# A change to a kernel

A Trainium2 kernel in raw Bass. Each change is traced through the code before it is run; then its result is given, and at the end why.

## The inputs

From the reference program:

~~~python
kernel_name = 'mk_flamingo_gated_d2_seqx_r8_593f73'
~~~

The reference program's inputs, by name, type and shape:

~~~text
x: float32 [16, 128, 128]
ctx_1024: float32 [16, 77, 128]
fside_BxS2_0: float32 [16, 77]
g_xattn: float32 [2]
g_ffn: float32 [2]
L0_xattn_W_out: float32 [128, 128]
L0_xattn_b_out: float32 [128]
L0_ffn_expert_sel: float32 [16, 128]
L0_ffn_keys: float32 [16, 128, 32]
L0_ffn_values: float32 [16, 32, 128]
L0_ffn_route_scale: float32 [1]
L1_xattn_Wq: float32 [128, 1024]
L1_xattn_Wk: float32 [128, 1024]
L1_xattn_Wv: float32 [128, 1024]
L1_xattn_Wo: float32 [1024, 128]
L1_ffn_Wg: float32 [8, 128]
L1_ffn_W1: float32 [8, 128, 512]
L1_ffn_b1: float32 [8, 512]
L1_ffn_W2: float32 [8, 512, 128]
L1_ffn_b2: float32 [8, 128]
~~~

## The kernel

This version passes the check below. Parts that the changes do not touch are left out, as marked.

~~~python
from collections import namedtuple
from contextlib import ExitStack
import numpy as np
import concourse.bass as bass
from concourse import mybir
ALU = mybir.AluOpType
ACT = mybir.ActivationFunctionType
AX = mybir.AxisListType
F32 = mybir.dt.float32
F32R = mybir.dt.float32r
BF16 = mybir.dt.bfloat16
U32 = mybir.dt.uint32
P = 128
EPS = 1e-5
BIG = float(1 << 20)
def gated_layers_kernel(nc, t, out):
    NB, NQ, D = t["x"].shape[1], t["x"].shape[0], t["x"].shape[2]
    NK = t["ind"].shape[0]
    NH = t["wqT"].shape[0] * t["wqT"].shape[1] // 64
    HD = 64
    NE0 = t["selT"].shape[1]
    H0 = t["keys"].shape[1]
    ES = H0 // NE0
    TOPK0 = 4
    NE = t["wgT"].shape[1]
    HID = t["w1"].shape[2]
    MC = HID // P
    T = NB * NQ
    CAP = int(round(2 * T * 1.05 / NE))
    ST = -(-CAP // P)
    TAIL = CAP - (ST - 1) * P
    HALF = CAP // 2
    RW = D + 4
    HCUT = [0, 5, 10, 16]
    GB = 4
    GN = GB * NK
    assert NQ == D == P and NH == 16 and CAP % 2 == 0
    ctx = ExitStack()
    with ctx:
        def sb(name, shape, dt=F32):
            return ctx.enter_context(nc.sbuf_tensor(name, shape, dt))
        def sem(name):
            return ctx.enter_context(nc.semaphore(name))
        x_sb = sb("x_sb", [P, NB, D])
        res = sb("res", [P, NB, D])
        G = sb("G", [P, NB, NH * NK])
        ctxT = sb("ctxT", [P, NB * NK])
        ctx_split = sb("ctx_split", [P, 2, NB * NK], F32R)
        wv_hi = sb("wv_hi", [P, NH * HD], F32R)
        wv_lo = sb("wv_lo", [P, NH * HD], F32R)
        m_hi = sb("m_hi", [P, NH * P], F32R)
        m_lo = sb("m_lo", [P, NH * P], F32R)
        stage = sb("stage", [P, 4, NH * HD])
# ... lines 54 to 56 left out
        vals = sb("vals", [P, H0 // P, D])
        wo = sb("wo", [P, NH * HD // P, D])
# ... lines 59 to 62 left out
        gates = sb("gates", [P, 5])
        tg = sb("tg", [P, 4])
        valg = sb("valg", [P, 1])
        ident = sb("ident", [P, P])
        ones_bf = sb("ones_bf", [P, P], BF16)
        before = sb("before", [P, P], BF16)
# ... lines 69 to 131 left out
        def over_g(n):
            a = cut[0]
            cut[0] += n
            assert cut[0] <= NB * NH * NK
            return g_flat[:, a:a + n]
# ... lines 137 to 142 left out
        YS = ((0, 2), (2, ST - 1), (ST - 1, ST))
# ... lines 144 to 147 left out
        banks = [ctx.enter_context(nc.psum_tensor(f"bank{n}", [P, 512], F32)) for n in range(8)]
        B0, B1, B2, B3, B4, B5, B6, B7 = banks
        slots_dram = nc.dram_tensor("slots", [NE * CAP, RW], F32, kind="Internal").ap()
        names = """ld_m ld_ctx ld_gates ld_wv ld_x ld_w ld_b2 consts tanh_ready xb_ready m_mm m_hi_ready m_lo_ready
        ctx_split wv_hi_ready wv_split g_mm g_act g_dve scaled
        st0 st1 st2 st3 mv0 mv1 mv2 mv3 ve0 ve1 ve2 ve3 rs0 rs1 rs2 rs3 xn0 xn1 xn2 xn3
        xn0_t xn1_t xn2_t xn3_t xnT0 xnT1 xnT2 xnT3
        ctA_ready s0_mm nm0_ready p0_ready v0_mm v0_ready ri0_ready p0_t p0T_ready o0_mm x1_ready
# ... lines 156 to 164 left out
        S = namedtuple("Semaphores", names)(*[sem(n) for n in names])
        block = ctx.enter_context(nc.Block())
        LAG = 5
        Batches = namedtuple("Batches", "i l n0 n1 n2 n3 n4")
        def at(eng, s, n):
            if not isinstance(n, int) or n > 0:
                eng.wait_ge(s, n)
        def own_wait(eng):
            eng.wait_ge(S.consts, 1)
        def pipeline(eng, step):
            def batches(i):
                if not isinstance(i, int):
                    return Batches(i, *[i - k for k in range(LAG + 1)])
                return Batches(i, *[i - k if 0 <= i - k < NB else None for k in range(LAG + 1)])
            for i in range(LAG + 1):
                step(batches(i))
            with eng.Fori(LAG + 2, NB + 1) as i:
                step(batches(i - 1))
            for i in range(NB, NB + LAG):
                step(batches(i))
        def bank_read(pe, n, *readings):
            for s, per, nth, place, ago in readings:
                b = n.i - 1 - place - ago
                if not isinstance(b, int) or 0 <= b < NB:
                    pe.wait_ge(s, per * b + nth)
                    return
        def cols(n, w):
            return bass.ds(n * w, w) if not isinstance(n, int) else slice(n * w, n * w + w)
        def one(n):
            return bass.ds(n, 1) if not isinstance(n, int) else slice(n, n + 1)
        def row_of(tensor, n):
            return tensor[:, one(n), :].rearrange("p o d -> p (o d)")
        @block.sync
        def _(sp):
            sp.dma_start(stage[:, 0, :], t["wqT"].rearrange("p m d -> p (m d)")).then_inc(S.ld_m, 16)
            sp.dma_start(stage[:, 1, :], t["wkT"].rearrange("p m d -> p (m d)")).then_inc(S.ld_m, 16)
            sp.dma_start(ctxT[:, :], t["ctxT"]).then_inc(S.ld_ctx, 16)
            sp.dma_start(x_sb[:, :, :], t["x"]).then_inc(S.ld_x, 16)
            for g, at_g in ((t["g_xattn"], 0), (t["g_ffn"], 2), (t["rscale"], 4)):
                n = g.shape[1]
                sp.dma_start(gates[:, at_g:at_g + n], g.broadcast_to([P, n])).then_inc(S.ld_gates, 16)
            sp.dma_start(bout[:, :], t["bout"].broadcast_to([P, D])).then_inc(S.ld_gates, 16)
            sp.dma_start(stage[:, 2, :], t["wv"]).then_inc(S.ld_wv, 16)
# ... lines 208 to 219 left out
            def step(n):
                if n.n0 is not None:
                    at(sp, S.s0_mm, n.n0)
                    at(sp, S.v0_mm, n.n0)
                    sp.dma_start(ctA[:, :], t["ctxT"][:, cols(n.n0, NK)]).then_inc(S.ctA_ready, 16)
                if n.n2 is not None:
                    at(sp, S.v1_mm, 2 * n.n2)
                    sp.dma_start(ctD[:, :, :].bitcast(F32), ctx_split[:, :, cols(n.n2, NK)].bitcast(F32)).then_inc(S.ctD_ready, 16)
                if n.n4 is not None:
                    sp.wait_ge(S.x3_ready, n.n4 + 1)
                    sp.dma_start(out[cols(n.n4, P), :], row_of(res, n.n4)).then_inc(S.out_rows, 16)
            sp.wait_ge(S.ctx_split, 2)
            pipeline(sp, step)
            def load(e, n):
                at(sp, S.xeT_mm, e - 1)
                at(sp, S.tok_conv, e - 1)
                if isinstance(e, int):
                    lo = slice(e * CAP, e * CAP + (ST - 1) * P)
                    hi = slice(e * CAP + (ST - 1) * P, (e + 1) * CAP)
                else:
                    lo = bass.ds(e * CAP, (ST - 1) * P)
                    hi = bass.ds(e * CAP + (ST - 1) * P, TAIL)
                sp.dma_start(xe[n][:, 0:ST - 1, :],
                             slots_dram[lo, :].rearrange("(s p) c -> p s c", p=P)).then_inc((S.xe_load0, S.xe_load1)[n], 16)
                sp.dma_start(xe[n][0:TAIL, ST - 1, :], slots_dram[hi, :]).then_inc((S.xe_load0, S.xe_load1)[n], 16)
            def weights(e, n):
                at(sp, S.y_mm, 3 * (e - 1))
                sp.dma_start(w1_sb[n], t["w1"][one(e), :, :].rearrange("o p h -> p (o h)")).then_inc((S.w_load0, S.w_load1)[n], 16)
                sp.dma_start(w2_sb[n], t["w2"][one(e), :, :, :].rearrange("o p m d -> p (o m) d")).then_inc((S.w_load0, S.w_load1)[n], 16)
# ... lines 249 to 265 left out
        def _(pool):
# ... lines 267 to 283 left out
            pool.affine_select(out=before[:, :], in_=ones_bf[:, :], compare_op=ALU.is_gt, fill=0.0, base=0,
                               pattern=[[1, P]], channel_multiplier=-1).then_inc(S.consts, 1)
            pool.wait_ge(S.tanh_ready, 1)
            pool.tensor_scalar(bout[:, :], bout[:, :], tg[:, 0:1], None, ALU.mult).then_inc(S.xb_ready, 1)
            pool.wait_ge(S.xb_ready, 1)
            pool.wait_ge(S.ld_x, 16)
            pool.tensor_tensor(res[:, :, :], x_sb[:, :, :], bout[:, None, :].broadcast_to([P, NB, D]),
                               ALU.add).then_inc(S.xb_ready, 1)
            pool.wait_ge(S.mv0, 1)
            pool.tensor_tensor(ve0[:, :], mv0[:, :, 1], eps[:, :].broadcast_to([P, NB]), ALU.add).then_inc(S.ve0, 1)
            pool.wait_ge(S.ve0, 1)
            pool.tensor_tensor(rs0[:, :], ve0[:, :], mhalf[:, :].broadcast_to([P, NB]), ALU.pow).then_inc(S.rs0, 1)
            pool.tensor_tensor(valg[:, :], tg[:, 2:3], gates[:, 4:5], ALU.mult).then_inc(S.scaled, 1)
            pool.wait_ge(S.scaled, 1)
            pool.wait_ge(S.ld_w, 16 * 8)
            pool.tensor_scalar(vals[:, :, :], vals[:, :, :], valg[:, :], None, ALU.mult).then_inc(S.scaled, 1)
            pool.wait_ge(S.ld_wv, 16)
            pool.tensor_copy(wv_hi[:, :], stage[:, 2, :]).then_inc(S.wv_hi_ready, 1)
            pool.wait_ge(S.wv_hi_ready, 1)
            pool.tensor_tensor(wv_lo[:, :], stage[:, 2, :], wv_hi[:, :].bitcast(F32), ALU.subtract).then_inc(S.wv_split, 1)
            pool.tensor_scalar(wo[:, :, :], wo[:, :, :], tg[:, 1:2], None, ALU.mult).then_inc(S.scaled, 1)
            def rstd(k, n):
                at(pool, [S.xn0, S.xn1, S.xn2, S.xn3][k], n)
                pool.wait_ge([S.ve0, S.ve1, S.ve2, S.ve3][k], n + 1)
                pool.tensor_tensor(rs[k][:, :], ve[k][:, :], mhalf[:, :], ALU.pow).then_inc([S.rs0, S.rs1, S.rs2, S.rs3][k], 1)
            def var_eps(k, n):
                pool.wait_ge([S.mv0, S.mv1, S.mv2, S.mv3][k], n + 1)
                pool.tensor_tensor(ve[k][:, :], mv[k][:, 1:2], eps[:, :], ALU.add).then_inc([S.ve0, S.ve1, S.ve2, S.ve3][k], 1)
            def step(n):
                if n.n2 is not None:
                    at(pool, S.v1_ready, 2 * n.n2)
                    pool.tensor_copy(indD[:, :], ind[:, one(n.n2)]).then_inc(S.indD_ready, 1)
                if n.n1 is not None:
                    var_eps(2, n.n1)
                if n.n4 is not None:
                    at(pool, S.sc0_done, 16 * n.n4)
                    at(pool, S.sc1_done, 16 * n.n4)
                    pool.tensor_copy(rows[:, :, D:D + 1], token[:, one(n.n4)][:, None, :].broadcast_to([P, 2, 1])).then_inc(S.tok_ready, 1)
                if n.n1 is not None:
                    rstd(2, n.n1)
                if n.n2 is not None:
                    pool.wait_ge(S.ri1_ready, n.n2 + 1)
                    at(pool, S.p1_t, 4 * n.n2)
                    pool.tensor_tensor(p1n[:, :, :], p1[:, :, :], ri1[:, :, None].broadcast_to([P, NH, NK]),
                                       ALU.mult).then_inc(S.p1n_ready, 1)
                if n.n0 is not None:
                    var_eps(1, n.n0)
                    rstd(1, n.n0)
                if n.n4 is not None:
                    k = 1 + n.n4
                    pool.wait_ge(S.pos_ready, k)
                    pool.wait_ge(S.carry_ready, k)
                    at(pool, S.sidx_ready, n.n4)
                    pool.tensor_tensor(slot[:, :, :], pos[:, :, :], sgn[:, :, :], ALU.mult).then_inc(S.slot_a, 1)
                    pool.wait_ge(S.slot_a, k + 1)
                    pool.tensor_tensor(pos[:, 1, :], pos[:, 1, :], carry[:, 0, :], ALU.add).then_inc(S.slot_c, 1)
                    pool.tensor_tensor(slot[:, :, :], slot[:, :, :], slot0[:, :, :], ALU.add).then_inc(S.slot_b, 1)
                    own_wait(pool)
                    pool.wait_ge(S.slot_c, k)
                    pool.tensor_scalar(over[:, :, :], pos[:, :, :], float(CAP), BIG, ALU.is_ge, ALU.mult).then_inc(S.slot_d, 1)
                    pool.wait_ge(S.slot_b, k)
                    pool.wait_ge(S.slot_d, k)
                    pool.tensor_tensor(slot[:, :, :], slot[:, :, :], over[:, :, :], ALU.add).then_inc(S.slot_e, 1)
                    pool.wait_ge(S.slot_e, k)
                    pool.tensor_tensor(slot[:, :, :], slot[:, :, :], oh[:, :, :], ALU.mult).then_inc(S.slot_f, 1)
                    own_wait(pool)
                    pool.wait_ge(S.sidx_ready, k)
                    pool.wait_ge(S.cw_ready, k)
                    pool.wait_ge(S.tok_ready, k)
                    if isinstance(n.n4, int) and n.n4 == 0:
                        pool.wait_ge(S.init_rows, 32 * NE)
                    for c, done in ((0, S.sc0_done), (1, S.sc1_done)):
                        pool.indirect_dma_start(slots_dram, bass.IndirectOffsetOnAxis(ap=sidx[:, c:c + 1], axis=0),
                                                rows[:, c, :], None, bounds_check=NE * CAP - 1,
                                                oob_is_err=False).then_inc(done, 16)
                if n.n3 is not None:
                    var_eps(3, n.n3)
                    rstd(3, n.n3)
# ... lines 362 to 364 left out
            def bias(e, n):
                at(pool, S.h_ready, 2 * MC * (e - 1))
                pool.tensor_copy(b1e[n][:, :], b1[:, cols(e, MC)]).then_inc(S.b1_ready, 1)
# ... lines 368 to 392 left out
        def _(pe):
# ... lines 394 to 401 left out
            pe.wait_ge(S.m_lo_ready, 8)
            pe.wait_ge(S.ctx_split, 2)
            def g_group(g):
                for h in range(NH):
                    k = NH // 2 * g + h // 2
                    at(pe, S.g_act if h % 2 == 0 else S.g_dve, k - 3)
                    c = cols(g, GN)
                    w = slice(P * h, P * h + P)
                    dst = banks[h % 8][:, 0:GN]
                    pe.matmul(dst, m_hi[:, w], ctx_split[:, 0, c], start=True, stop=False)
                    pe.matmul(dst, m_hi[:, w], ctx_split[:, 1, c], start=False, stop=False)
                    pe.matmul(dst, m_lo[:, w], ctx_split[:, 0, c], start=False, stop=True).then_inc(S.g_mm, 1)
            g_group(0)
            with pe.Fori(1, NB // GB) as g:
                g_group(g)
            pe.wait_ge(S.g_act, NB // GB * NH // 2)
            pe.wait_ge(S.g_dve, NB // GB * NH // 2)
            pe.wait_ge(S.scaled, 3)
            pe.wait_ge(S.wv_split, 1)
            pe.wait_ge(S.consts, 1)
            pe.wait_ge(S.ld_w, 16 * 8)
            def context(bank, heads):
                for h in heads:
                    mm = pe.matmul(bank[HD * (h % 2):HD * (h % 2) + HD, P * (h // 2 % 4):P * (h // 2 % 4) + P],
                                   v1[:, HD * h:HD * h + HD], p1T[:, P * h:P * h + P], start=True, stop=True)
                return mm
            def values(j, bank):
                c = slice(512 * j, 512 * j + 512)
                pe.matmul(bank[0:NK, :], ctD[:, 0, :], wv_hi[:, c], start=True, stop=False)
                pe.matmul(bank[0:NK, :], ctD[:, 0, :], wv_lo[:, c], start=False, stop=False)
                pe.matmul(bank[0:NK, :], ctD[:, 1, :], wv_hi[:, c], start=False, stop=True).then_inc(S.v1_mm, 1)
            def scores(j, n, bank):
                a, b = HCUT[j] * NK, HCUT[j + 1] * NK
                pe.matmul(bank[:, 0:b - a], xnT[2][:, :], row_of(G, n)[:, a:b], start=True, stop=True).then_inc(S.s1_mm, 1)
            def probs_t(j, bank):
                for h in range(4 * j, 4 * j + 4):
                    mm = pe.transpose(bank[0:NK, P * (h % 4):P * (h % 4) + P], p1n[:, h, :], ident[:, :])
                mm.then_inc(S.p1_t, 1)
            def step(n):
                if n.n0 is not None:
                    pe.wait_ge(S.xn0, n.n0 + 1)
                    at(pe, S.hw_ready, n.n0)
                    pe.transpose(B1[:, 0:P], xn[0][:, :], ident[:, :]).then_inc(S.xn0_t, 1)
                if n.n3 is not None:
                    pe.wait_ge(S.v1_ready, 2 * n.n3 + 2)
                    pe.wait_ge(S.p1T_act, 2 * n.n3 + 2)
                    context(B5, range(8, 12))
                if n.n0 is not None:
                    pe.wait_ge(S.ctA_ready, 16 * n.n0 + 16)
                    at(pe, S.x2_ready, n.n0)
                    pe.matmul(B0[0:NK, 0:D], ctA[:, :], woutT[:, :], start=True, stop=True).then_inc(S.v0_mm, 1)
                    pe.wait_ge(S.xnT0, n.n0 + 1)
                    pe.matmul(B1[:, 0:NK], xnT[0][:, :], ctA[:, :], start=True, stop=True).then_inc(S.s0_mm, 1)
                if n.n2 is not None:
                    pe.wait_ge(S.ctD_ready, 16 * n.n2 + 16)
                    bank_read(pe, n, (S.x3_ready, 1, 1, 3, 1), (S.p1_exp, 3, 1, 1, 1), (S.v1_ready, 2, 1, 2, 1))
                    values(0, B2)
# ... lines 459 to 462 left out
                if n.n0 is not None:
                    pe.wait_ge(S.v0_ready, n.n0 + 1)
                    pe.wait_ge(S.p0_ready, n.n0 + 1)
                    pe.transpose(B0[0:NK, 0:P], p0[:, :], ident[:, :]).then_inc(S.p0_t, 1)
                if n.n3 is not None:
                    pe.wait_ge(S.p1T_dve, 2 * n.n3 + 2)
                    context(B5, range(12, 16)).then_inc(S.pv_mm, 1)
                if n.n4 is not None:
                    pe.wait_ge(S.xnT3, n.n4 + 1)
                    pe.matmul(B3[:, 0:NE], xnT[3][:, :], wgT[:, :], start=True, stop=True).then_inc(S.rg_mm, 1)
                if n.n0 is not None:
                    pe.wait_ge(S.p0T_ready, n.n0 + 1)
                    pe.matmul(B0[:, 0:D], p0T[:, :], v0[:, :], start=True, stop=True).then_inc(S.o0_mm, 1)
                if n.n1 is not None:
                    pe.wait_ge(S.xn2, n.n1 + 1)
                    bank_read(pe, n, (S.p0_ready, 1, 1, 0, 0), (S.hw_ready, 1, 1, 0, 1), (S.carry_ready, 1, 1, 4, 1),
                              (S.xnT2, 1, 1, 1, 1))
# ... lines 480 to 483 left out
                if n.n1 is not None:
                    pe.wait_ge(S.xnT2, n.n1 + 1)
                    bank_read(pe, n, (S.v1_ready, 2, 1, 2, 0), (S.x3_ready, 1, 1, 3, 1), (S.p1_exp, 3, 1, 1, 1))
                    scores(0, n.n1, B2)
# ... lines 488 to 493 left out
                if n.n4 is not None:
# ... lines 495 to 498 left out
                    pe.matmul(B1[:, 0:2 * NE], before[:, :], ohf, start=True, stop=True)
                    pe.matmul(B1[:, 2 * NE:4 * NE], ones_bf[:, :], ohf, start=True, stop=True).then_inc(S.pos_mm, 1)
                if n.n0 is not None:
                    pe.wait_ge(S.xn1, n.n0 + 1)
                    pe.transpose(B0[:, 0:P], xn[1][:, :], ident[:, :]).then_inc(S.xn1_t, 1)
                if n.n2 is not None:
                    bank_read(pe, n, (S.p1T_dve, 2, 2, 2, 1))
                    probs_t(1, B6)
                if n.n0 is not None:
                    pe.wait_ge(S.xnT1, n.n0 + 1)
                    pe.matmul(B0[:, 0:NE0], xnT[1][:, :], selT[:, :], start=True, stop=True).then_inc(S.r0_mm, 1)
                    bank_read(pe, n, (S.carry_ready, 1, 1, 4, 0), (S.xnT2, 1, 1, 1, 0), (S.p0_ready, 1, 1, 0, 0))
                    pe.matmul(B1[:, :], xnT[1][:, :], keys[:, :], start=True, stop=True).then_inc(S.h0_mm, 1)
                if n.n1 is not None:
                    bank_read(pe, n, (S.v1_ready, 2, 2, 2, 0), (S.p1_exp, 3, 3, 1, 1))
                    scores(2, n.n1, B4)
                if n.n2 is not None:
# ... lines 516 to 522 left out
                if n.n3 is not None:
                    pe.wait_ge(S.cT_act, n.n3 + 1)
                    bank_read(pe, n, (S.p1_exp, 3, 1, 1, 0), (S.v1_ready, 2, 1, 2, 0), (S.x3_ready, 1, 1, 3, 1))
                    for m in range(4):
# ... lines 527 to 529 left out
                    for m in range(H0 // P):
                        mm = pe.transpose(B0[:, P * m:P * m + P], hw[:, P * m:P * m + P], ident[:, :])
                    mm.then_inc(S.hw_t, 1)
                if n.n3 is not None:
                    pe.wait_ge(S.cT_dve, n.n3 + 1)
                    for m in range(4, 8):
                        mm = pe.matmul(B2[:, 0:D], cT[:, m, :], wo[:, m, :], start=False, stop=m == 7)
                    mm.then_inc(S.o1_mm, 1)
                if n.n0 is not None:
                    pe.wait_ge(S.hwT_ready, n.n0 + 1)
                    for m in range(H0 // P):
                        mm = pe.matmul(B0[:, 0:D], hwT[:, P * m:P * m + P], vals[:, m, :], start=m == 0, stop=m == H0 // P - 1)
                    mm.then_inc(S.y0_mm, 1)
                if n.n2 is not None:
                    pe.wait_ge(S.p1T_act, 2 * n.n2 + 1)
                    context(B3, range(0, 4)).then_inc(S.pv_mm, 1)
            pipeline(pe, step)
            def columns(e, n):
                pe.wait_ge((S.xe_load0, S.xe_load1)[n], 16 * (e - n) + 32)
                at(pe, S.xeT_act, e)
                at(pe, S.xeT_dve, e)
                at(pe, S.yb_ready, 3 * (e - 1))
                for s in range(ST):
                    k = P if s < ST - 1 else TAIL
                    mm = pe.transpose(banks[s // 4][:, P * (s % 4):P * (s % 4) + k], xe[n][0:k, s, 0:D], ident[0:k, 0:k])
                mm.then_inc(S.xeT_mm, 1)
            def hidden(e, n):
                pe.wait_ge((S.w_load0, S.w_load1)[n], 16 * (e - n) + 32)
                pe.wait_ge(S.xeT_act, e + 1)
                pe.wait_ge(S.xeT_dve, e + 1)
                for m in range(MC):
                    for j in range(2):
                        k = 2 * m + j
                        at(pe, S.h_ready, 2 * MC * e + k - 3)
                        pe.matmul(banks[2 + k % 4][:, 0:HALF], w1_sb[n][:, P * m:P * m + P],
                                  xeT[n][:, HALF * j:HALF * j + HALF], start=True, stop=True).then_inc(S.h_mm, 1)
# ... lines 566 to 578 left out
            def expert(e, n):
                columns(e + 1, 1 - n)
                y_rows(e, n)
                hidden(e + 1, 1 - n)
# ... lines 583 to 590 left out
        def _(act):
            for q in range(4):
                act.wait_ge(S.m_mm, q + 1)
                for o in range(2):
                    dst = m_hi[:, :].rearrange("p (h d) -> p h d", d=P)[:, 4 * q + o:4 * q + o + 3:2, :]
                    act.copy(dst, banks[q + 4 * o][:, 0:2 * P].rearrange("p (h d) -> p h d", d=P)).then_inc(S.m_hi_ready, 1)
            act.wait_ge(S.ld_gates, 16 * 4)
            act.activation(tg[:, :], gates[:, 0:4], ACT.Tanh, bias=0.0).then_inc(S.tanh_ready, 1)
            def g_group(g):
                for h in range(0, NH, 2):
                    act.wait_ge(S.g_mm, NH * g + h + 1)
                    dst = G[:, cols(g, GB), NK * h:NK * h + NK]
                    act.copy(dst, banks[h % 8][:, 0:GN].rearrange("p (b k) -> p b k", k=NK)).then_inc(S.g_act, 1)
            g_group(0)
            with act.Fori(1, NB // GB) as g:
                g_group(g)
            def step(n):
                if n.n0 is not None:
                    act.wait_ge(S.xn0_t, n.n0 + 1)
                    at(act, S.s0_mm, n.n0)
                    act.mul(xnT[0][:, :], B1[:, 0:P], float(D) ** -0.5).then_inc(S.xnT0, 1)
                if n.n3 is not None:
                    act.wait_ge(S.pv_mm, 2 * n.n3 + 1)
                    at(act, S.o1_mm, n.n3)
                    act.copy(cT[:, 0:4, :], B3[:, :].rearrange("p (m q) -> p m q", q=NQ)).then_inc(S.cT_act, 1)
                if n.n0 is not None:
                    act.wait_ge(S.v0_mm, n.n0 + 1)
                    at(act, S.o0_mm, n.n0)
                    act.activation(v0[:, :], B0[0:NK, 0:D], ACT.Copy, scale=tg[0:NK, 0:1]).then_inc(S.v0_ready, 1)
                    act.wait_ge(S.nm0_ready, n.n0 + 1)
                    at(act, S.p0_t, n.n0)
                    at(act, S.ri0_ready, n.n0)
                    act.activation(p0[:, :], B1[:, 0:NK], ACT.Exp, bias=nm0[:, :], accum_out=sum0[:, :]).then_inc(S.p0_ready, 1)
                if n.n4 is not None:
                    act.wait_ge(S.xn3_t, n.n4 + 1)
                    act.copy(xnT[3][:, :], B3[:, 0:P]).then_inc(S.xnT3, 1)
                if n.n0 is not None:
                    act.wait_ge(S.p0_t, n.n0 + 1)
                    act.copy(p0T[:, :], B0[0:NK, 0:P]).then_inc(S.p0T_ready, 1)
                if n.n2 is not None:
                    act.wait_ge(S.v1_mm, 2 * n.n2 + 1)
                    act.wait_ge(S.indD_ready, n.n2 + 1)
                    at(act, S.pv_mm, 2 * n.n2 - 1 if not isinstance(n.n2, int) or n.n2 > 0 else 0)
                    act.activation(v1[:, 0:512], B2[0:NK, :], ACT.Copy, scale=indD[:, :]).then_inc(S.v1_ready, 1)
                if n.n1 is not None:
                    act.wait_ge(S.xn2_t, n.n1 + 1)
                    at(act, S.s1_mm, 3 * n.n1)
                    act.mul(xnT[2][:, :], B1[:, 0:P], float(HD) ** -0.5).then_inc(S.xnT2, 1)
# ... lines 639 to 643 left out
                if n.n2 is not None:
                    act.wait_ge(S.v1_mm, 2 * n.n2 + 2)
                    at(act, S.pv_mm, 2 * n.n2)
                    act.activation(v1[:, 512:1024], B4[0:NK, :], ACT.Copy, scale=indD[:, :]).then_inc(S.v1_ready, 1)
                if n.n0 is not None:
                    act.wait_ge(S.xn1_t, n.n0 + 1)
                    at(act, S.h0_mm, n.n0)
                    act.copy(xnT[1][:, :], B0[:, 0:P]).then_inc(S.xnT1, 1)
                    act.wait_ge(S.r0_mm, n.n0 + 1)
                    at(act, S.er1_ready, n.n0)
                    act.activation(er[:, :], B0[:, 0:NE0], ACT.Exp, bias=0.0, scale=-1.0).then_inc(S.er_ready, 1)
                def softmax_exp(j, bank):
                    act.wait_ge(S.nm1_ready, 3 * n.n1 + 1 + j)
                    if j == 0:
                        at(act, S.p1n_ready, n.n1)
                    for h in range(HCUT[j], HCUT[j + 1]):
                        c = NK * (h - HCUT[j])
                        last = act.activation(p1[:, h, :], bank[:, c:c + NK], ACT.Exp, bias=nm1[:, h:h + 1],
                                              accum_out=sum1[:, h:h + 1])
                    last.then_inc(S.p1_exp, 1)
# ... lines 664 to 666 left out
                if n.n2 is not None:
                    act.wait_ge(S.p1_t, 4 * n.n2 + 1)
                    at(act, S.pv_mm, 2 * n.n2 - 1 if not isinstance(n.n2, int) or n.n2 > 0 else 0)
                    act.copy(p1T[:, 0:512], B5[0:NK, :]).then_inc(S.p1T_act, 1)
                    act.wait_ge(S.p1_t, 4 * n.n2 + 3)
                    at(act, S.pv_mm, 2 * n.n2)
                    act.copy(p1T[:, 1024:1536], B7[0:NK, :]).then_inc(S.p1T_act, 1)
                if n.n0 is not None:
                    act.wait_ge(S.hw_t, n.n0 + 1)
                    at(act, S.y0_mm, n.n0)
                    act.copy(hwT[:, :], B0[:, :]).then_inc(S.hwT_ready, 1)
                if n.n1 is not None:
                    softmax_exp(2, B4)
            pipeline(act, step)
            act.activation(eps_gelu[:, :], eps[:, :], ACT.Gelu, bias=0.0)
            def expert(e, n):
                act.wait_ge(S.xeT_mm, e + 1)
                act.copy(xeT[n][:, 0:512], banks[0][:, :]).then_inc(S.xeT_act, 1)
                for m in range(MC):
                    for j in range(2):
                        k = 2 * m + j
                        act.wait_ge(S.h_mm, 2 * MC * e + k + 1)
                        at(act, S.y_mm, 3 * (e - 1))
                        act.wait_ge(S.b1_ready, e + 1)
                        act.activation(hT[n][:, m, HALF * j:HALF * j + HALF], banks[2 + k % 4][:, 0:HALF], ACT.Gelu,
                                       bias=b1e[n][:, m:m + 1]).then_inc(S.h_ready, 1)
# ... lines 693 to 698 left out
        def _(dve):
# ... lines 700 to 711 left out
            def g_group(g, with_stats=False):
                for h in range(1, NH, 2):
                    if with_stats:
                        for b in (h - 1, h):
                            own_wait(dve)
                            dve.wait_ge(S.ld_x, 16)
                            dve.bn_stats(st0[:, b, :], x_sb[:, b, :]).then_inc(S.st0, 1)
                    dve.wait_ge(S.g_mm, NH * g + h + 1)
                    dst = G[:, cols(g, GB), NK * h:NK * h + NK]
                    dve.tensor_copy(dst, banks[h % 8][:, 0:GN].rearrange("p (b k) -> p b k", k=NK)).then_inc(S.g_dve, 1)
            g_group(0, True)
            for b in range(NB):
                own_wait(dve)
                dve.wait_ge(S.st0, b + 1)
                last = dve.bn_aggr(mv0[:, b, :], st0[:, b, :])
            last.then_inc(S.mv0, 1)
            with dve.Fori(1, NB // GB) as g:
                g_group(g)
            dve.wait_ge(S.xb_ready, 2)
            dve.wait_ge(S.rs0, 1)
            def stats(k, n, ready):
                own_wait(dve)
                dve.wait_ge(ready, n + 1)
                dve.bn_stats(st[k][:, :], row_of(res, n)).then_inc([S.st0, S.st1, S.st2, S.st3][k], 1)
            def mean_var(k, n):
                own_wait(dve)
                dve.wait_ge([S.st0, S.st1, S.st2, S.st3][k], n + 1)
                at(dve, [S.ve0, S.ve1, S.ve2, S.ve3][k], n)
                dve.bn_aggr(mv[k][:, :], st[k][:, :]).then_inc([S.mv0, S.mv1, S.mv2, S.mv3][k], 1)
            def normed(k, n, dst, reader):
                dve.wait_ge([S.rs0, S.rs1, S.rs2, S.rs3][k], n + 1)
                at(dve, reader, n)
                dve.tensor_scalar(dst, row_of(res, n), mv[k][:, 0:1], rs[k][:, :], ALU.subtract,
                                  ALU.mult).then_inc([S.xn0, S.xn1, S.xn2, S.xn3][k], 1)
            def row_max(j, n, bank):
                nh = HCUT[j + 1] - HCUT[j]
                dve.wait_ge(S.s1_mm, 3 * n + 1 + j)
                at(dve, S.p1_exp, 3 * n - 2 + j if not isinstance(n, int) or n > 0 else 0)
                dve.tensor_reduce(nm1[:, HCUT[j]:HCUT[j + 1]], bank[:, 0:nh * NK].rearrange("p (h k) -> p h k", k=NK), AX.X,
                                  ALU.max, negate=True).then_inc(S.nm1_ready, 1)
            def step(n):
                if n.n2 is not None:
                    dve.wait_ge(S.p1_exp, 3 * n.n2 + 3)
                    at(dve, S.p1n_ready, n.n2)
                    dve.reciprocal(ri1[:, :], sum1[:, :]).then_inc(S.ri1_ready, 1)
                if n.n4 is not None:
# ... lines 758 to 761 left out
                    x3 = res[:, one(n.n4), :].broadcast_to([P, 2, D])
                    dve.tensor_scalar(rows[:, :, 0:D], x3, mv[3][:, 0:1], rs[3][:, :], ALU.subtract, ALU.mult).then_inc(S.xn3, 1)
                if n.n0 is not None:
                    dve.wait_ge(S.s0_mm, n.n0 + 1)
# ... lines 766 to 835 left out
                if n.n0 is not None:
# ... lines 837 to 859 left out
                    dve.scalar_tensor_tensor(out=hw[:, :].rearrange("p (e s) -> p e s", s=ES),
                                             in0=B1[:, :].rearrange("p (e s) -> p e s", s=ES), scalar=0.0,
                                             in1=w0[:, :, None].broadcast_to([P, NE0, ES]), op0=ALU.max,
                                             op1=ALU.mult).then_inc(S.hw_ready, 1)
                if n.n1 is not None:
                    row_max(2, n.n1, B4)
                if n.n2 is not None:
                    dve.wait_ge(S.p1_t, 4 * n.n2 + 4)
                    at(dve, S.pv_mm, 2 * n.n2)
                    dve.tensor_copy(p1T[:, 1536:2048], B6[0:NK, :]).then_inc(S.p1T_dve, 1)
                if n.n3 is not None:
                    dve.wait_ge(S.o1_mm, n.n3 + 1)
                    dve.tensor_tensor(row_of(res, n.n3), B2[:, 0:D], row_of(res, n.n3), ALU.add).then_inc(S.x3_ready, 1)
                    stats(3, n.n3, S.x3_ready)
                    mean_var(3, n.n3)
                if n.n0 is not None:
                    dve.wait_ge(S.y0_mm, n.n0 + 1)
                    dve.tensor_tensor(row_of(res, n.n0), B0[:, 0:D], row_of(res, n.n0), ALU.add).then_inc(S.x2_ready, 1)
                    stats(2, n.n0, S.x2_ready)
                    mean_var(2, n.n0)
            pipeline(dve, step)
            dve.wait_ge(S.ld_b2, 16)
            def slots_in(e, n):
                dve.wait_ge(S.xeT_mm, e + 1)
                dve.tensor_copy(xeT[n][:, 512:CAP], banks[1][:, 0:TAIL]).then_inc(S.xeT_dve, 1)
                at(dve, S.add_done, 16 * ST * (e - 1))
                dve.tensor_copy(tok_u[n][:, 0:ST - 1], xe[n][:, 0:ST - 1, D])
                dve.tensor_copy(tok_u[n][0:TAIL, ST - 1:ST], xe[n][0:TAIL, ST - 1, D:D + 1])
                dve.tensor_copy(gate_e[n][:, 0:ST - 1, :], xe[n][:, 0:ST - 1, D + 1:D + 2])
                dve.tensor_copy(gate_e[n][0:TAIL, ST - 1, :], xe[n][0:TAIL, ST - 1, D + 1:D + 2]).then_inc(S.tok_conv, 1)
            def rows_out(e, n):
                for j, (a, b) in enumerate(YS):
                    k = P if j < 2 else TAIL
                    yj = ye[n][0:k, a:b, :]
                    dve.wait_ge(S.y_mm, 3 * e + 1 + j)
                    dve.tensor_tensor(yj, (banks[6], banks[7], banks[1])[j][0:k, 0:D * (b - a)].rearrange("p (s d) -> p s d", d=D),
                                      b2[0:k, one(e), :].broadcast_to([k, b - a, D]), ALU.add).then_inc(S.yb_ready, 1)
                    if j > 0:
                        dve.wait_ge(S.tok_conv, e + 1)
                        dve.wait_ge(S.yb_ready, 3 * e + 1 + j)
                        dve.tensor_tensor(yj, yj, gate_e[n][0:k, a:b, :].broadcast_to([k, b - a, D]),
                                          ALU.mult).then_inc((S.yw1_ready, S.yw2_ready)[j - 1], 1)
# ... lines 902 to 910 left out
def kernel(x, ctx_1024, fside_BxS2_0, g_xattn, g_ffn, L0_xattn_W_out, L0_xattn_b_out, L0_ffn_expert_sel, L0_ffn_keys,
# ... lines 912 to 916 left out
    NB, NQ, D = x.shape
    E, _, H = L1_ffn_W1.shape
# ... lines 919 to 943 left out
    for name, a in lay.items():
        arrays[f"in_{name}"] = np.ascontiguousarray(a)
        t[name] = nc.dram_tensor(f"in_{name}", a.shape, mybir.dt.from_np(a.dtype), kind="ExternalInput").ap()
    pad = -(-int(round(2 * NB * NQ * 1.05 / E)) // P) * P
    out = nc.dram_tensor("out", (NB * NQ + pad, D), F32, kind="ExternalOutput").ap()
# ... lines 949 to 952 left out
~~~

## The check

Each version is built for the chip and then run in the instruction-level simulator with its race detector on. The run must end, and the outputs must be finite and agree with the reference within bounds. A version can fail by a data race, a semaphore race, a deadlock, NaN or inf, wrong values, a read of memory that it has not written, or a refusal by the build. The simulator fills memory that was never written with NaN and refuses most reads of bytes that still belong to an earlier tile.

## Change 1, to the kernel above

~~~diff
--- before.py
+++ after.py
@@ -34,6 +34,9 @@
     HCUT = [0, 5, 10, 16]
     GB = 4
     GN = GB * NK
+    G_FIRST = 2
+    G_FILL = {1: (2, 2, 8, 2, 8, 1, 0), 2: (2, 1, 4, 0, 2, 0, 0)}
+    assert sum(map(sum, G_FILL.values())) == (NB // GB - G_FIRST) * NH
     assert NQ == D == P and NH == 16 and CAP % 2 == 0
     ctx = ExitStack()
     with ctx:
@@ -149,7 +152,7 @@
         B0, B1, B2, B3, B4, B5, B6, B7 = banks
         slots_dram = nc.dram_tensor("slots", [NE * CAP, RW], F32, kind="Internal").ap()
         names = """ld_m ld_ctx ld_gates ld_wv ld_x ld_w ld_b2 consts tanh_ready xb_ready m_mm m_hi_ready m_lo_ready
-        ctx_split wv_hi_ready wv_split g_mm g_act g_dve scaled
+        ctx_split wv_hi_ready wv_split g_mm g_act g_dve gf_mm gf_act scaled
         st0 st1 st2 st3 mv0 mv1 mv2 mv3 ve0 ve1 ve2 ve3 rs0 rs1 rs2 rs3 xn0 xn1 xn2 xn3
         xn0_t xn1_t xn2_t xn3_t xnT0 xnT1 xnT2 xnT3
         ctA_ready s0_mm nm0_ready p0_ready v0_mm v0_ready ri0_ready p0_t p0T_ready o0_mm x1_ready
@@ -188,6 +191,12 @@
                 if not isinstance(b, int) or 0 <= b < NB:
                     pe.wait_ge(s, per * b + nth)
                     return
+        def g_products(n, place):
+            counts = [G_FILL[i][p] for i in G_FILL for p in range(len(G_FILL[i]))]
+            if n.l is None or not isinstance(n.i, int) or n.i not in G_FILL:
+                return range(0)
+            k = len(G_FILL[1]) * (n.i - 1) + place
+            return range(sum(counts[:k]), sum(counts[:k + 1]))
         def cols(n, w):
             return bass.ds(n * w, w) if not isinstance(n, int) else slice(n * w, n * w + w)
         def one(n):
@@ -284,6 +293,7 @@
             pool.affine_select(out=before[:, :], in_=ones_bf[:, :], compare_op=ALU.is_gt, fill=0.0, base=0,
                                pattern=[[1, P]], channel_multiplier=-1).then_inc(S.consts, 1)
             pool.wait_ge(S.tanh_ready, 1)
+            pool.tensor_tensor(valg[:, :], tg[:, 2:3], gates[:, 4:5], ALU.mult).then_inc(S.scaled, 1)
             pool.tensor_scalar(bout[:, :], bout[:, :], tg[:, 0:1], None, ALU.mult).then_inc(S.xb_ready, 1)
             pool.wait_ge(S.xb_ready, 1)
             pool.wait_ge(S.ld_x, 16)
@@ -293,15 +303,6 @@
             pool.tensor_tensor(ve0[:, :], mv0[:, :, 1], eps[:, :].broadcast_to([P, NB]), ALU.add).then_inc(S.ve0, 1)
             pool.wait_ge(S.ve0, 1)
             pool.tensor_tensor(rs0[:, :], ve0[:, :], mhalf[:, :].broadcast_to([P, NB]), ALU.pow).then_inc(S.rs0, 1)
-            pool.tensor_tensor(valg[:, :], tg[:, 2:3], gates[:, 4:5], ALU.mult).then_inc(S.scaled, 1)
-            pool.wait_ge(S.scaled, 1)
-            pool.wait_ge(S.ld_w, 16 * 8)
-            pool.tensor_scalar(vals[:, :, :], vals[:, :, :], valg[:, :], None, ALU.mult).then_inc(S.scaled, 1)
-            pool.wait_ge(S.ld_wv, 16)
-            pool.tensor_copy(wv_hi[:, :], stage[:, 2, :]).then_inc(S.wv_hi_ready, 1)
-            pool.wait_ge(S.wv_hi_ready, 1)
-            pool.tensor_tensor(wv_lo[:, :], stage[:, 2, :], wv_hi[:, :].bitcast(F32), ALU.subtract).then_inc(S.wv_split, 1)
-            pool.tensor_scalar(wo[:, :, :], wo[:, :, :], tg[:, 1:2], None, ALU.mult).then_inc(S.scaled, 1)
             def rstd(k, n):
                 at(pool, [S.xn0, S.xn1, S.xn2, S.xn3][k], n)
                 pool.wait_ge([S.ve0, S.ve1, S.ve2, S.ve3][k], n + 1)
@@ -412,12 +413,10 @@
                     pe.matmul(dst, m_hi[:, w], ctx_split[:, 1, c], start=False, stop=False)
                     pe.matmul(dst, m_lo[:, w], ctx_split[:, 0, c], start=False, stop=True).then_inc(S.g_mm, 1)
             g_group(0)
-            with pe.Fori(1, NB // GB) as g:
+            for g in range(1, G_FIRST):
                 g_group(g)
-            pe.wait_ge(S.g_act, NB // GB * NH // 2)
-            pe.wait_ge(S.g_dve, NB // GB * NH // 2)
-            pe.wait_ge(S.scaled, 3)
-            pe.wait_ge(S.wv_split, 1)
+            pe.wait_ge(S.g_act, G_FIRST * NH // 2)
+            pe.wait_ge(S.g_dve, G_FIRST * NH // 2)
             pe.wait_ge(S.consts, 1)
             pe.wait_ge(S.ld_w, 16 * 8)
             def context(bank, heads):
@@ -437,7 +436,21 @@
                 for h in range(4 * j, 4 * j + 4):
                     mm = pe.transpose(bank[0:NK, P * (h % 4):P * (h % 4) + P], p1n[:, h, :], ident[:, :])
                 mm.then_inc(S.p1_t, 1)
+            def g_fill(n, place):
+                for q in g_products(n, place):
+                    g, hh = G_FIRST + q // NH, q % NH
+                    at(pe, S.gf_act, q - 2)
+                    c = cols(g, GN)
+                    w = slice(P * hh, P * hh + P)
+                    dst = banks[5 + q % 3][:, 0:GN]
+                    pe.matmul(dst, m_hi[:, w], ctx_split[:, 0, c], start=True, stop=False)
+                    pe.matmul(dst, m_hi[:, w], ctx_split[:, 1, c], start=False, stop=False)
+                    pe.matmul(dst, m_lo[:, w], ctx_split[:, 0, c], start=False, stop=True).then_inc(S.gf_mm, 1)
             def step(n):
+                if isinstance(n.i, int) and n.i == 3:
+                    pe.wait_ge(S.gf_act, (NB // GB - G_FIRST) * NH)
+                    pe.wait_ge(S.wv_split, 1)
+                    pe.wait_ge(S.scaled, 3)
                 if n.n0 is not None:
                     pe.wait_ge(S.xn0, n.n0 + 1)
                     at(pe, S.hw_ready, n.n0)
@@ -452,6 +465,7 @@
                     pe.matmul(B0[0:NK, 0:D], ctA[:, :], woutT[:, :], start=True, stop=True).then_inc(S.v0_mm, 1)
                     pe.wait_ge(S.xnT0, n.n0 + 1)
                     pe.matmul(B1[:, 0:NK], xnT[0][:, :], ctA[:, :], start=True, stop=True).then_inc(S.s0_mm, 1)
+                g_fill(n, 0)
                 if n.n2 is not None:
                     pe.wait_ge(S.ctD_ready, 16 * n.n2 + 16)
                     bank_read(pe, n, (S.x3_ready, 1, 1, 3, 1), (S.p1_exp, 3, 1, 1, 1), (S.v1_ready, 2, 1, 2, 1))
@@ -464,6 +478,7 @@
                     pe.wait_ge(S.v0_ready, n.n0 + 1)
                     pe.wait_ge(S.p0_ready, n.n0 + 1)
                     pe.transpose(B0[0:NK, 0:P], p0[:, :], ident[:, :]).then_inc(S.p0_t, 1)
+                g_fill(n, 1)
                 if n.n3 is not None:
                     pe.wait_ge(S.p1T_dve, 2 * n.n3 + 2)
                     context(B5, range(12, 16)).then_inc(S.pv_mm, 1)
@@ -473,6 +488,7 @@
                 if n.n0 is not None:
                     pe.wait_ge(S.p0T_ready, n.n0 + 1)
                     pe.matmul(B0[:, 0:D], p0T[:, :], v0[:, :], start=True, stop=True).then_inc(S.o0_mm, 1)
+                g_fill(n, 2)
                 if n.n1 is not None:
                     pe.wait_ge(S.xn2, n.n1 + 1)
                     bank_read(pe, n, (S.p0_ready, 1, 1, 0, 0), (S.hw_ready, 1, 1, 0, 1), (S.carry_ready, 1, 1, 4, 1),
@@ -501,6 +517,7 @@
                 if n.n0 is not None:
                     pe.wait_ge(S.xn1, n.n0 + 1)
                     pe.transpose(B0[:, 0:P], xn[1][:, :], ident[:, :]).then_inc(S.xn1_t, 1)
+                g_fill(n, 3)
                 if n.n2 is not None:
                     bank_read(pe, n, (S.p1T_dve, 2, 2, 2, 1))
                     probs_t(1, B6)
@@ -509,6 +526,7 @@
                     pe.matmul(B0[:, 0:NE0], xnT[1][:, :], selT[:, :], start=True, stop=True).then_inc(S.r0_mm, 1)
                     bank_read(pe, n, (S.carry_ready, 1, 1, 4, 0), (S.xnT2, 1, 1, 1, 0), (S.p0_ready, 1, 1, 0, 0))
                     pe.matmul(B1[:, :], xnT[1][:, :], keys[:, :], start=True, stop=True).then_inc(S.h0_mm, 1)
+                g_fill(n, 4)
                 if n.n1 is not None:
                     bank_read(pe, n, (S.v1_ready, 2, 2, 2, 0), (S.p1_exp, 3, 3, 1, 1))
                     scores(2, n.n1, B4)
@@ -530,6 +548,7 @@
                     for m in range(H0 // P):
                         mm = pe.transpose(B0[:, P * m:P * m + P], hw[:, P * m:P * m + P], ident[:, :])
                     mm.then_inc(S.hw_t, 1)
+                g_fill(n, 5)
                 if n.n3 is not None:
                     pe.wait_ge(S.cT_dve, n.n3 + 1)
                     for m in range(4, 8):
@@ -537,9 +556,12 @@
                     mm.then_inc(S.o1_mm, 1)
                 if n.n0 is not None:
                     pe.wait_ge(S.hwT_ready, n.n0 + 1)
+                    if isinstance(n.n0, int) and n.n0 == 0:
+                        pe.wait_ge(S.scaled, 2)
                     for m in range(H0 // P):
                         mm = pe.matmul(B0[:, 0:D], hwT[:, P * m:P * m + P], vals[:, m, :], start=m == 0, stop=m == H0 // P - 1)
                     mm.then_inc(S.y0_mm, 1)
+                g_fill(n, 6)
                 if n.n2 is not None:
                     pe.wait_ge(S.p1T_act, 2 * n.n2 + 1)
                     context(B3, range(0, 4)).then_inc(S.pv_mm, 1)
@@ -602,8 +624,21 @@
                     dst = G[:, cols(g, GB), NK * h:NK * h + NK]
                     act.copy(dst, banks[h % 8][:, 0:GN].rearrange("p (b k) -> p b k", k=NK)).then_inc(S.g_act, 1)
             g_group(0)
-            with act.Fori(1, NB // GB) as g:
+            act.wait_ge(S.ld_wv, 16)
+            act.copy(wv_hi[:, :], stage[:, 2, :]).then_inc(S.wv_hi_ready, 1)
+            act.wait_ge(S.scaled, 1)
+            act.wait_ge(S.ld_w, 16 * 8)
+            act.activation(vals[:, :, :], vals[:, :, :], ACT.Copy, scale=valg[:, :]).then_inc(S.scaled, 1)
+            act.wait_ge(S.tanh_ready, 1)
+            act.activation(wo[:, :, :], wo[:, :, :], ACT.Copy, scale=tg[:, 1:2]).then_inc(S.scaled, 1)
+            for g in range(1, G_FIRST):
                 g_group(g)
+            def g_fill(n, place):
+                for q in g_products(n, place):
+                    g, hh = G_FIRST + q // NH, q % NH
+                    act.wait_ge(S.gf_mm, q + 1)
+                    act.copy(G[:, cols(g, GB), NK * hh:NK * hh + NK],
+                             banks[5 + q % 3][:, 0:GN].rearrange("p (b k) -> p b k", k=NK)).then_inc(S.gf_act, 1)
             def step(n):
                 if n.n0 is not None:
                     act.wait_ge(S.xn0_t, n.n0 + 1)
@@ -621,12 +656,15 @@
                     at(act, S.p0_t, n.n0)
                     at(act, S.ri0_ready, n.n0)
                     act.activation(p0[:, :], B1[:, 0:NK], ACT.Exp, bias=nm0[:, :], accum_out=sum0[:, :]).then_inc(S.p0_ready, 1)
+                g_fill(n, 0)
                 if n.n4 is not None:
                     act.wait_ge(S.xn3_t, n.n4 + 1)
                     act.copy(xnT[3][:, :], B3[:, 0:P]).then_inc(S.xnT3, 1)
                 if n.n0 is not None:
                     act.wait_ge(S.p0_t, n.n0 + 1)
                     act.copy(p0T[:, :], B0[0:NK, 0:P]).then_inc(S.p0T_ready, 1)
+                g_fill(n, 1)
+                g_fill(n, 2)
                 if n.n2 is not None:
                     act.wait_ge(S.v1_mm, 2 * n.n2 + 1)
                     act.wait_ge(S.indD_ready, n.n2 + 1)
@@ -652,6 +690,7 @@
                     act.wait_ge(S.r0_mm, n.n0 + 1)
                     at(act, S.er1_ready, n.n0)
                     act.activation(er[:, :], B0[:, 0:NE0], ACT.Exp, bias=0.0, scale=-1.0).then_inc(S.er_ready, 1)
+                g_fill(n, 3)
                 def softmax_exp(j, bank):
                     act.wait_ge(S.nm1_ready, 3 * n.n1 + 1 + j)
                     if j == 0:
@@ -671,10 +710,13 @@
                     act.wait_ge(S.p1_t, 4 * n.n2 + 3)
                     at(act, S.pv_mm, 2 * n.n2)
                     act.copy(p1T[:, 1024:1536], B7[0:NK, :]).then_inc(S.p1T_act, 1)
+                g_fill(n, 4)
                 if n.n0 is not None:
                     act.wait_ge(S.hw_t, n.n0 + 1)
                     at(act, S.y0_mm, n.n0)
                     act.copy(hwT[:, :], B0[:, :]).then_inc(S.hwT_ready, 1)
+                g_fill(n, 5)
+                g_fill(n, 6)
                 if n.n1 is not None:
                     softmax_exp(2, B4)
             pipeline(act, step)
@@ -725,7 +767,9 @@
                 dve.wait_ge(S.st0, b + 1)
                 last = dve.bn_aggr(mv0[:, b, :], st0[:, b, :])
             last.then_inc(S.mv0, 1)
-            with dve.Fori(1, NB // GB) as g:
+            dve.wait_ge(S.wv_hi_ready, 1)
+            dve.tensor_tensor(wv_lo[:, :], stage[:, 2, :], wv_hi[:, :].bitcast(F32), ALU.subtract).then_inc(S.wv_split, 1)
+            for g in range(1, G_FIRST):
                 g_group(g)
             dve.wait_ge(S.xb_ready, 2)
             dve.wait_ge(S.rs0, 1)
@@ -750,6 +794,16 @@
                 dve.tensor_reduce(nm1[:, HCUT[j]:HCUT[j + 1]], bank[:, 0:nh * NK].rearrange("p (h k) -> p h k", k=NK), AX.X,
                                   ALU.max, negate=True).then_inc(S.nm1_ready, 1)
             def step(n):
+                if n.n4 is not None:
+                    dve.wait_ge(S.o1_mm, n.n4 + 1)
+                    dve.tensor_tensor(row_of(res, n.n4), B2[:, 0:D], row_of(res, n.n4), ALU.add).then_inc(S.x3_ready, 1)
+                    stats(3, n.n4, S.x3_ready)
+                    mean_var(3, n.n4)
+                if n.n1 is not None:
+                    dve.wait_ge(S.y0_mm, n.n1 + 1)
+                    dve.tensor_tensor(row_of(res, n.n1), B0[:, 0:D], row_of(res, n.n1), ALU.add).then_inc(S.x2_ready, 1)
+                    stats(2, n.n1, S.x2_ready)
+                    mean_var(2, n.n1)
                 if n.n2 is not None:
                     dve.wait_ge(S.p1_exp, 3 * n.n2 + 3)
                     at(dve, S.p1n_ready, n.n2)
@@ -867,16 +921,6 @@
                     dve.wait_ge(S.p1_t, 4 * n.n2 + 4)
                     at(dve, S.pv_mm, 2 * n.n2)
                     dve.tensor_copy(p1T[:, 1536:2048], B6[0:NK, :]).then_inc(S.p1T_dve, 1)
-                if n.n3 is not None:
-                    dve.wait_ge(S.o1_mm, n.n3 + 1)
-                    dve.tensor_tensor(row_of(res, n.n3), B2[:, 0:D], row_of(res, n.n3), ALU.add).then_inc(S.x3_ready, 1)
-                    stats(3, n.n3, S.x3_ready)
-                    mean_var(3, n.n3)
-                if n.n0 is not None:
-                    dve.wait_ge(S.y0_mm, n.n0 + 1)
-                    dve.tensor_tensor(row_of(res, n.n0), B0[:, 0:D], row_of(res, n.n0), ALU.add).then_inc(S.x2_ready, 1)
-                    stats(2, n.n0, S.x2_ready)
-                    mean_var(2, n.n0)
             pipeline(dve, step)
             dve.wait_ge(S.ld_b2, 16)
             def slots_in(e, n):
~~~

### Trace

1. Hunks in order.
 - Constants: `G_FIRST = 2`, `G_FILL`, and an assert on the sum.
 - Two new semaphores, `gf_mm` and `gf_act`.
 - `g_products` maps a trip and place to product indices.
 - Pool: `valg` moves up; the `vals`, `wv_hi`, `wv_lo` and `wo` work is removed.
 - PE: groups 0 and 1 run up front with waits cut to 16; `g_fill` uses banks 5 to 7; a guard sits at `n.i == 3`; `scaled >= 2` comes before the first y0.
 - ACT: `wv_hi`, `vals` and `wo` move here, along with seven `g_fill` places.
 - DVE: `wv_lo` moves here; the x3 and x2 adds move from the end of a step to its start under n4 and n1.

2. Counts. `G_FILL[1]` sums to 2+2+8+2+8+1+0 = 23 and `G_FILL[2]` to 2+1+4+0+2 = 9, so 32 in all. The assert then needs NB // GB = 4, so NB = 16. `Batches` gives l = i, n0 = i-1, n1 = i-2, n2 = i-3, n3 = i-4, n4 = i-5. Trips 1 and 2 are among the static trips 0 to 5, so `isinstance(n.i, int)` holds there; the dynamic trips give `range(0)`. Indices by place:
 - Trip 1: 0-1, 2-3, 4-11, 12-13, 14-21, 22, none.
 - Trip 2: 23-24, 25, 26-29, none, 30-31, none, none.
 PE and ACT call all seven places in the same index order, so product q goes with copy q.

3. Is a fill bank overwritten before it is copied? Product q writes bank 5+q%3, last used by q-3. `at(pe, S.gf_act, q - 2)` needs copies 0 to q-3 complete. For q = 3 it waits 1, for q = 14 it waits 12, for q = 31 it waits 29. Products 0 to 2 follow the group 1 use of banks 5 to 7; the waits `g_act >= 16` and `g_dve >= 16` equal 8 copies times two groups on each engine. ACT reads after `gf_mm >= q+1`, set by the third matmul of the group. PE writes and ACT reads never meet in one bank.

4. Do other users of banks 5 to 7 collide? The printed users of B5, B6 and B7 belong to n2 or n3, so the earliest is trip 3. The guard there waits for `gf_act >= 32`. `scores(1)` is in left-out lines and its bank is not printed. In trip 2 it follows `scores(0)` on PE, which waits `xnT2 >= 1`; ACT issues xnT2 after places 0 to 2, so copies through 29 have finished by then (ACT is FIFO). Products 30 and 31 use banks 5 and 6. Even bank 7 would therefore be free for it.

5. Can PE and ACT block each other in trip 1?
 - PE issues q = 0, 1 with no wait. ACT reaches place 0 after the p0 exponent, which needs only s0 and DVE.
 - PE issues p0_t before q = 2, 3; q = 3 waits copy 0, which needs nothing later.
 - ACT copies p0T before place 1, so PE gets `p0T_ready` and issues o0 and q = 4 to 11. q = 11 waits 9, copied while ACT stands in place 2.
 - Place 3 (q = 12, 13) waits 10 and 11, both place 2 copies. Then xnT1, r0 and er run; ACT copies 12 and 13 after er, and er needs r0, which does not depend on those copies.
 - Place 4: q = 15 waits 13, reachable because r0 has been issued. All eight copies precede ACT's wait on `hw_t`, and PE issues the hw transposes after place 4.
 - Place 5: q = 22 waits 20, a place 4 copy. ACT does hwT before copy 22, and PE needs only hwT for y0.
 No cycle appears.

6. Trip 2: q = 23, 24 wait 21 and 22, done in trip 1. q = 25 waits 23, copied at trip 1 place 5. q = 26 to 29 wait 24 to 27, served by places 0, 1 and 2. q = 30, 31 wait 28 and 29. ACT's copies 30 and 31 follow its earlier softmax work, which needs scores 0 and 1; those precede place 4 on PE. `softmax_exp(2)` follows on ACT. Trip 3's PE guard needs nothing from a trip 3 PE instruction: gf_act, wv_split and scaled are all raised earlier.

7. Could `S.scaled` be met by different increments? Pool makes the first. ACT waits `scaled >= 1`, then its `vals` activation gives 2 and `wo` gives 3. The ACT queue is strict FIFO by the Trainium skill's queue descriptions, so 2 means vals. PE waits 2 before the first y0 and 3 at trip 3, ahead of the first `wo` use at n3 (trip 4). The order is fixed.

8. Are operands of the moved work written first? `valg` is read by ACT after `scaled >= 1`. `tg` is read after `tanh_ready`, so the same-engine read has a semaphore. `gates[:, 4:5]` is covered because tanh waited `ld_gates` 64. ACT waits `ld_wv` for stage slot 2 and `ld_w` 128 for vals and wo. DVE waits `wv_hi_ready` before subtracting, which carries the `ld_wv` order along. Activation with a [P,1] scale is a form the Trainium skill gives, and the passing kernel already runs `ACT.Copy` with one for `v0`. PE reads wv_hi and wv_lo first in `values` at trip 3, after `wv_split >= 1`.

9. Startup order: ACT holds group 1 until ld_w and valg arrive. Pool reaches valg after consts and tanh only. DVE's wait on `wv_hi_ready` follows group 0, and ACT's copy also needs only group 0. PE group 1 waits on both engines, but neither needs group 1 first. Pool's `mv0` wait is served before DVE's new wait. No cycle in the printed lines; where ld_w is issued is not fully printed.

10. DVE move: the end of trip i and the start of trip i+1 are adjacent in the queue. Old n3 at i is i-4; new n4 at i+1 is i-4. Old n0 at i is i-1; new n1 at i+1 is i-1. Edges: batch 15's x3 moves from trip 19 to 20, and its x2 from 16 to 17; the last static trip is 20. Batch 0's x2 moves from trip 1 to 2, still before PE's `x2_ready >= 1` wait needs it. The actual order on DVE is unchanged, and the waits inside travel with the blocks.

11. G coverage: fills write rows 8 to 15, all sixteen heads. PE reads row n in trip n+2, so row 8 is first read in trip 10, past the trip 3 guard; rows 0 to 7 come from groups 0 and 1. The `over_g` views alias G; the lines that define them are left out. m_hi and m_lo now stay live into trip 2; the printed lines show no later writer of them or of ctx_split, though lines 69 to 131 are left out.

12. Weighing: bank reuse, ACT/PE interleaving, semaphore order and the shifted DVE blocks all check out. The riskiest new access is the fill matmul into banks 5 to 7 beside ACT's copies, closed by `at(pe, S.gf_act, q - 2)` and the trip 3 guard. The remaining doubt is an unseen alias of m_hi or G. The forecast is a pass.

Verdict before the run: it passes the check (chance of passing: 82 in 100).

### Result

The version passed the check.

## Why change 1 passed

A near version deadlocked:

~~~text
DeadlockException: Deadlock detected!
simulate(): machine quiescent with 39 timeline(s) still parked — deadlock:
  core 0 I-1037: parked on SemWait { wait: SyncWait { sync_type: semaphore, id: 120, ant_name: Some("gf_act"), wait_mode: sem_ge_imm, wait_value: Some(28), wait_reg: None }, receive_overhead_ns: 29 }
  core 0 I-2275: parked on SemWait { wait: SyncWait { sync_type: semaphore, id: 144, ant_name: Some("xn2_t"), wait_mode: sem_ge_imm, wait_value: Some(1), wait_reg: None }, receive_overhead_ns: 8 }
~~~

From that version to this one (the hunks that bear on the fault; 9 others are left out):

~~~diff
--- before.py
+++ after.py
@@ -35,6 +35,6 @@
     GB = 4
     GN = GB * NK
-    G_FIRST = 1
-    G_FILL = {1: (2, 2, 9, 2, 7, 2, 0), 2: (2, 1, 7, 2, 8, 2, 2)}
+    G_FIRST = 2
+    G_FILL = {1: (2, 2, 8, 2, 8, 1, 0), 2: (2, 1, 4, 0, 2, 0, 0)}
     assert sum(map(sum, G_FILL.values())) == (NB // GB - G_FIRST) * NH
     assert NQ == D == P and NH == 16 and CAP % 2 == 0
@@ -664,4 +665,5 @@
                     act.copy(p0T[:, :], B0[0:NK, 0:P]).then_inc(S.p0T_ready, 1)
                 g_fill(n, 1)
+                g_fill(n, 2)
                 if n.n2 is not None:
                     act.wait_ge(S.v1_mm, 2 * n.n2 + 1)
@@ -682,5 +684,4 @@
                     at(act, S.pv_mm, 2 * n.n2)
                     act.activation(v1[:, 512:1024], B4[0:NK, :], ACT.Copy, scale=indD[:, :]).then_inc(S.v1_ready, 1)
-                g_fill(n, 2)
                 if n.n0 is not None:
                     act.wait_ge(S.xn1_t, n.n0 + 1)
~~~

The fragile place is trip 2, place 2. Fills rotate through three banks, `banks[5 + q % 3]`, and `at(pe, S.gf_act, q - 2)` holds product q until copies 0 to q-3 are done. This rule comes from the code. PE issues place 2 before the n1 part that waits `S.xn2` and leads to the xn2 transpose. ACT must therefore copy place 2 before its own `act.wait_ge(S.xn2_t, n.n1 + 1)`. It does: `g_fill(n, 2)` follows `g_fill(n, 1)` directly, so q = 26 to 29, which wait for 24 to 27, are all served.

In the near version ACT's place 2 came after the xn2_t wait. Its trip 1 holds 24 products, so trip 2 place 2 is q = 27 to 33. q = 30 waits `gf_act` 28, which needs copy 27. ACT had made 0 to 26 and stood at `xn2_t` 1, while PE could not reach that transpose. Both values are in the message; it names no engines, but in the printed lines only PE waits on `gf_act` and only ACT waits on `xn2_t`. The transpose itself is in left-out lines.

The smaller counts alone would not have sufficed: with the old ACT order, q = 29 would wait for 27 and need copy 26 (not run).

On a chip. No chip run of this version is shown, and a pass in the simulator leaves that open.

The trace in hindsight. The forecast was right. Step 6 decided it, with "served by places 0, 1 and 2", but it did not test ACT's place 2 against the xn2_t wait; step 4 supplied part of that with "ACT issues xnT2 after places 0 to 2". Step 5 is false in "PE needs only hwT for y0": at `n.n0 == 0`, which is trip 1, PE also waits `pe.wait_ge(S.scaled, 2)`. That is harmless, since ACT raises it before the pipeline. Step 9's "ACT's copy also needs only group 0" omits `act.wait_ge(S.ld_wv, 16)`, which step 8 names; that too is harmless, since the sync queue issues that load with no wait before it. Step 4 and step 6 on `scores(1)`, step 9 on Pool reaching `valg` and on `ld_w`, and step 11 on aliases rested on left-out lines. The pass settles those for the simulator.

To carry over. When work is slotted into two in-order engines through a ring of three banks, check for each slot that the copies its products wait for precede, on the consumer, any wait on something the producer issues after that slot.
